# A change to a kernel

A Trainium2 kernel in raw Bass. Each change is traced through the code before it is run; then its result is given, and at the end why.

## The kernel

This version passes the check below. Parts that the changes do not touch are left out, as marked.

~~~python
from contextlib import ExitStack
import concourse.bass as bass
from concourse import mybir
ALU = mybir.AluOpType
ACT = mybir.ActivationFunctionType
F32 = mybir.dt.float32
F32R = mybir.dt.float32r
BF16 = mybir.dt.bfloat16
I32 = mybir.dt.int32
U8 = mybir.dt.uint8
AX_X = mybir.AxisListType.X
P = 128
# ... lines 13 to 19 left out
MAGIC = 12582912.0
def xattn_bitffn_kernel(nc, x, ctx_in, mask, wq, bq, wk, bk, wv, bv, wo, bo, w1, b1, w2, b2, out):
    NB, S, D = x.shape
    S2 = ctx_in.shape[1]
    F = w1.shape[0]
    HD = 32
    HG = P // HD
    G = D // P
    T = S // P
    KD = D // P
    KF = F // P
    U = G * T
    CH = 512
    FC = F // CH
    GK = HG * S2
    SCALE = float(HD) ** -0.5
    assert S == CH and D == CH and GK <= CH and T == G and FC == 4 and KF == 16 and NB > 2
# ... lines 37 to 40 left out
    UP0, GELU0, SQ0, ABS0, QH0, HF0, DOWN0, YOUT0 = 14, 17, 18, 18, 19, 21, 22, 24
    XR = 6
    QR = 6
    TURNS, PROJ, MASK_AT, HIDE_AT, X_AT, CTX_AT, STATS_AT, LN1_AT = {}, {2: ("v", 0, 0)}, {}, {}, {}, {}, {}, {}
    for b in range(1, NB):
# ... lines 46 to 54 left out
        for u, (kind, k) in turns.items():
            TURNS[base + u] = (kind, b, k)
        for u, (kind, g) in proj.items():
            PROJ[base + u] = (kind, b, g)
        MASK_AT[base + 9] = b
        HIDE_AT[base + 11] = b
        for i in range(2):
            STATS_AT[base + stats[i]] = (b, (2 * i, 2 * i + 1))
            LN1_AT.setdefault(base + norm[i], []).append((b, i))
        if b + 1 < NB:
            X_AT[base + (10 if b == 1 else 6)] = b + 1
            CTX_AT[base + 11] = b + 1
# ... lines 67 to 83 stand in the diff
    Y = [("x", 0, 0), ("k", 0, 0)]
    for n in range(NU):
# ... lines 86 to 98 stand in the diff
        k = tile_at(n, DOWN0)
        if k is not None:
            Y.append(("d", k, 0))
    AJ += [("w", NT - 2, 0), ("o", NT - 1, 0), ("w", NT - 1, 0)]
    Y.append(("d", NT - 5, 0))
    YT_N = {use: i for i, use in enumerate(YT)}
    AJ_N = {use: i for i, use in enumerate(AJ)}
    Y_N = {use: i for i, use in enumerate(Y)}
    YT_ACT = {use: i for i, use in enumerate(use for use in YT if use[0] != "k")}
    AJ_ACT = {use: i for i, use in enumerate(use for use in AJ if use[0] in ("q", "k", "o"))}
    with ExitStack() as stack:
        def sb(name, shape, dt=F32):
            return stack.enter_context(nc.sbuf_tensor(name, shape, dt))
# ... lines 112 to 115 left out
        ident = sb("ident", [P, P])
# ... lines 117 to 120 left out
        bv_row = sb("bv_row", [S2, D])
        bo_row = sb("bo_row", [P, D])
        b1_row = sb("b1_row", [P, F])
        b2_row = sb("b2_row", [P, D])
        wq_h = sb("wq_h", [P, KD, D], F32R)
        wq_l = sb("wq_l", [P, KD, D], F32R)
        wo_h = sb("wo_h", [P, KD, D], F32R)
        wo_l = sb("wo_l", [P, KD, D], F32R)
        wk_s = sb("wk_s", [P, KD, D])
        wv_s = sb("wv_s", [P, KD, D])
        w1T = sb("w1T", [P, KD, F], BF16)
        w2T = sb("w2T", [P, KF, D], BF16)
        w_abs = sb("w_abs", [P, 2, 4])
        w_mean = sb("w_mean", [P, 2])
        w_inv = sb("w_inv", [P, 2])
        w_deq = sb("w_deq", [P, 2])
        xn = sb("xn", [P, T, D])
        xnT_h = sb("xnT_h", [P, KD, S], F32R)
        xnT_l = sb("xnT_l", [P, KD, S], F32R)
        ctx_k = sb("ctx_k", [P, D])
# ... lines 141 to 144 left out
        v_s = sb("v_s", [S2, 2, D])
# ... lines 146 to 157 left out
        x2 = sb("x2", [P, XR, D])
        yw = sb("yw", [P, 2, D])
        bn2 = sb("bn2", [P, T, 6])
        mv2 = sb("mv2", [P, T, 2])
        yq = sb("yq", [P, 6, T])
        y_deq = sb("y_deq", [P, 8])
# ... lines 164 to 169 stand in the diff
        q_hT = sb("q_hT", [P, 2, KF, P], BF16)
        ones = q_xT[:, 0, 0:2].rearrange("p k q -> p (k q)").bitcast(F32)
        mask0_in = yw[:].rearrange("p a d -> p (a d)").bitcast(I32)[:, 0:T * S2].rearrange("p (t c) -> p t c", t=T)
        stage = x2[:, 0:T].rearrange("p t d -> p (t d)")
        q_h_tail = xn[:, 0:2].rearrange("p t d -> p (t d)").bitcast(BF16)
        sq_tail = xn[:, 2:4].rearrange("p t d -> p (t d)").bitcast(BF16)
        ps_s = [psum(f"ps_s{i}", [P, CH]) for i in range(HG)]
        ps_t = psum("ps_t", [P, CH])
        ps_a = psum("ps_a", [P, CH])
        ps_z = psum("ps_z", [P, CH])
# ... lines 180 to 186 stand in the diff
            xres_ready x2_ready ln2_part ln2_stats y_sub y_abs y_scales y_magic qx_ready y_math ydeq_ready x2b2_ready
            z_full z_evac gelu_done sq_done h_abs h_scales h_magic qh_ready h_rms hdeq_ready y_full y_evac last_magic qh_last""".split()
        names += [f"piece{p}_in" for p in range(8)] + [f"first{t}_in" for t in range(T)]
        names += [f"res{i}_in" for i in range(XR)] + [f"out{i}" for i in range(XR)]
        names += [f"qxT{i}_in" for i in range(3)] + [f"qhT{i}_in" for i in range(2)]
        s = {n: sem(n) for n in names}
        def wait(eng, name, count):
            if count > 0:
                eng.wait_ge(s[name], count)
        x_v = x.rearrange("b (t p) d -> b p t d", p=P)
        xt_v = x.rearrange("b (t p) d -> b t p d", p=P)
        mask_v = mask.rearrange("b o (t p) k -> (b o) p t k", p=P)
        out_v = out.rearrange("b (t p) d -> b t p d", p=P)
        w1_v = w1.rearrange("(j c p) d -> j p c d", p=P, c=KF // 4)
# ... lines 201 to 207 stand in the diff
        def y_bank(k):
            return ps_t if k >= NT - 4 and k % 2 == 0 else ps_y
        def rounded(k):
            return q_h_tail if k >= NT - 4 and k % 2 else q_h[:]
        def z_bank(j):
            return (ps_z, ps_s[0], ps_s[1])[(j - Z0) % 3] if j > Z0 else ps_z
        def turn_bank(use):
            i = YT_N[use]
            return (ps_t, ps_y, ps_z, ps_s[1], ps_s[2], ps_y)[i] if i < FIRST else ps_y
        def q_bank(a, g):
# ... lines 218 to 227 stand in the diff
            def load_piece(p):
                m, j = divmod(p, 4)
                if m == 0:
                    dst, src = piece_buf[p].rearrange("p (c d) -> p c d", d=D), w1_v[j]
                else:
                    dst, src = piece_buf[p], w2_v[j]
                sp.dma_start(dst, src).then_inc(s[f"piece{p}_in"], 16)
# ... lines 235 to 241 stand in the diff
                wait(sp, "qx_ready", k + 1)
                wait(sp, "z_full", FC * (k - 2))
                sp.dma_start_transpose(q_xT[:, k % 3], q_x[:, k % 2]).then_inc(s[f"qxT{k % 3}_in"], 16)
            def turn_h(k):
                if k == NT - 1:
                    sp.wait_ge(s["qh_last"], 1)
# ... lines 248 to 253 stand in the diff
                wait(sp, "y_evac", k + 1)
                sp.dma_start(out_v[b, t], x2[:, x2_at(k)]).then_inc(s[f"out{x2_at(k)}"], 16)
            def slot(n):
# ... lines 257 to 266 stand in the diff
                    store(k)
                k = tile_at(n, RX0)
                if k is not None:
                    turn_x(k)
                k = tile_at(n, LOAD0)
                if k is not None:
                    load_residual(k)
                k = tile_at(n, QH0)
                if k is not None:
                    turn_h(k)
                if n in MASK_AT:
                    b = MASK_AT[n]
                    wait(sp, "turn_full", YT_N[("k", b, 0)] + 1)
                    sp.dma_start(mask_in, mask_v[b]).then_inc(s["mask_in"], 16)
                if n in X_AT:
                    b = X_AT[n]
                    wait(sp, "turn_full", YT_N[("x", b - 1, 3)] + 1)
                    sp.dma_start(xn[:], x_v[b]).then_inc(s["x_in"], 16)
                if n in CTX_AT:
                    b = CTX_AT[n]
                    wait(sp, "hidden_ready", b)
                    sp.dma_start(ctx_s, ctx_in[b]).then_inc(s["ctx_in"], 16)
            for t in range(T):
                sp.dma_start(xn[:, t], xt_v[0, t]).then_inc(s[f"first{t}_in"], 16)
            sp.dma_start(ctx_s, ctx_in[0]).then_inc(s["ctx_in"], 16)
            sp.dma_start(stage.rearrange("p (k n) -> p k n", k=KD), wq.rearrange("(k p) n -> p k n", p=P)
                         ).then_inc(s["wq_in"], 16)
            sp.dma_start(wk_s[:], wk.rearrange("(k p) n -> p k n", p=P)).then_inc(s["wk_in"], 16)
            sp.dma_start(mask0_in, mask_v[0]).then_inc(s["mask_in"], 16)
            for p in range(4):
                load_piece(p)
            sp.dma_start(wv_s[:], wv.rearrange("(k p) n -> p k n", p=P)).then_inc(s["wv_in"], 16)
            wait(sp, "turn_full", YT_N[("x", 0, 3)] + 1)
            sp.dma_start(xn[:], x_v[1]).then_inc(s["x_in"], 16)
            wait(sp, "turn_full", YT_N[("k", 0, 0)] + 1)
            sp.dma_start(ctx_s, ctx_in[1]).then_inc(s["ctx_in"], 16)
            sp.wait_ge(s["wq_split"], 1)
            sp.dma_start(stage.rearrange("p (k n) -> p k n", k=KD), wo.rearrange("(k p) n -> p k n", p=P)
# ... lines 305 to 310 stand in the diff
            for n in range(NU):
                slot(n)
            turn_x(29)
            store(26)
            turn_x(30)
# ... lines 316 to 324 left out
            for i in range(XR):
                wait(sp, f"out{i}", 16 * len(range((i - 4) % XR, NT, XR)))
        @block.tensor
        def _(pe):
            def wait_free(use):
                kind, a, k = use
                if kind == "x":
                    wait(pe, "xT_low", KD * a + k + 1)
                elif kind == "k":
                    wait(pe, "keyT_ready", a + 1)
# ... lines 335 to 341 stand in the diff
                if YT_N[use] >= FIRST or use[0] == "k":
                    wait_free(Y[Y_N[use] - 1])
                return turn_bank(use)
            def a_bank(use):
                i = AJ_N[use]
                if i >= 1:
                    kind, a, g = AJ[i - 1]
                    if kind == "w":
                        wait(pe, "x2_ready", a + 1)
                    elif kind == "o":
# ... lines 352 to 357 stand in the diff
            def product3(bank, k, kinds):
                for i, (w, m) in enumerate(kinds):
                    last = nc.tensor.matmul(bank, w, m, start=(k == 0 and i == 0), stop=(k == KD - 1 and i == 2))
                return last
            def turn_xn(a, k):
                bank = turn_free(("x", a, k))
                wait(pe, "xn_ready", T * (a + 1))
                for t in range(T):
                    last = nc.tensor.transpose(bank[:, t * P:(t + 1) * P], xn[:, t, k * P:(k + 1) * P], ident[:])
                last.then_inc(s["turn_full"], 1)
            def turn_ctx(a):
                bank = turn_free(("c", a, 0))
                wait(pe, "ctx_in", 16 * (a + 1))
                for k in range(KD):
                    last = nc.tensor.transpose(bank[:, k * S2:(k + 1) * S2], ctx_s[:, k * P:(k + 1) * P],
                                               ident[0:S2, 0:S2])
                last.then_inc(s["turn_full"], 1)
            def turn_keys(a):
                bank = turn_free(("k", a, 0))
                wait(pe, "a_evac", AJ_ACT[("k", a, 0)] + 1)
                for g in range(G):
                    last = nc.tensor.transpose(bank[:, g * S2:(g + 1) * S2], ctx_s[:, g * P:(g + 1) * P],
                                               ident[0:S2, 0:S2])
                last.then_inc(s["turn_full"], 1)
            def project_ctx(a, what, w):
                bank = k_bank(a) if what == "k" and a == 0 else a_bank((what, a, 0))
                wait(pe, "turn_evac", YT_ACT[("c", a, 0)] + 1)
                for k in range(KD):
                    last = nc.tensor.matmul(bank[0:S2, :], ctxT[:, k], w[:, k], start=(k == 0), stop=(k == KD - 1))
                last.then_inc(s["a_full"], 1)
            def project_q(a, g):
                bank = q_bank(a, g) if a == 0 else a_bank(("q", a, g))
                if g == 0:
                    wait(pe, "xT_low", KD * (a + 1))
                for k in range(KD):
                    wh, wl = wq_h[:, k, g * P:(g + 1) * P], wq_l[:, k, g * P:(g + 1) * P]
                    last = product3(bank[:], k, ((wh, xnT_h[:, k]), (wh, xnT_l[:, k]), (wl, xnT_h[:, k])))
                last.then_inc(s["a_full"], 1)
            def scores(k):
# ... lines 397 to 401 left out
                for g in range(G):
                    for i in range(HG):
                        rows = slice(i * HD, (i + 1) * HD)
                        last = nc.tensor.matmul(ps_s[i][:, g * S2:(g + 1) * S2], qT[rows, k % QR, g],
                                                keyT[rows, a % 2, g], start=True, stop=True)
                last.then_inc(s["sc_full"], 1)
            def turn_probs(n):
# ... lines 409 to 412 left out
                for g in range(G):
                    last = nc.tensor.transpose(ps_t[0:S2, g * P:(g + 1) * P], prob[:, n % 3, g * S2:(g + 1) * S2],
                                               ident[:])
                last.then_inc(s["p_full"], 1)
            def attend(k):
                a = k // T
                bank = a_bank(("o", k, 0))
                wait(pe, "v_ready", a + 1)
                wait(pe, "p_evac", G * k + HG)
                for g in range(G):
                    for i in range(HG):
                        h = g * HG + i
                        last = nc.tensor.matmul(bank[i * HD:(i + 1) * HD, g * P:(g + 1) * P],
                                                v_s[:, a % 2, h * HD:(h + 1) * HD], probT[0:S2, i, g],
                                                start=True, stop=True)
                last.then_inc(s["a_full"], 1)
            def project_out(k):
                bank = a_bank(("w", k, 0))
                if k == 0:
                    pe.wait_ge(s["wo_split"], 1)
                for g in range(KD):
                    oh, ol = oT_h[:, k % 2, g], oT_l[:, k % 2, g]
                    last = product3(bank[:], g, ((oh, wo_h[:, g]), (oh, wo_l[:, g]), (ol, wo_h[:, g])))
                last.then_inc(s["a_full"], 1)
# ... lines 437 to 443 stand in the diff
                else:
                    wait(pe, "z_evac", j - 2)
                    if j <= Z0 + 2:
                        pe.wait_ge(s["exp_done"], NU)
                if c == 0:
                    wait(pe, f"qxT{k % 3}_in", 16 * (k // 3 + 1))
                bank = z_bank(j)
                for i in range(KD):
                    last = nc.tensor.matmul(bank[:], q_xT[:, k % 3, i], w1T[:, i, c * CH:(c + 1) * CH],
                                            start=(i == 0), stop=(i == KD - 1))
                last.then_inc(s["z_full"], 1)
# ... lines 455 to 461 stand in the diff
                        wait(pe, "p_evac", NU)
                        wait(pe, "y_evac", k - 1)
                    wait(pe, f"qhT{k % 2}_in", 16 * (k // 2 + 1))
                for f in range(8 * half, 8 * half + 8):
# ... lines 466 to 491 stand in the diff
                k = tile_at(n, ATT0)
# ... lines 493 to 501 stand in the diff
                    scores(n // G)
                if n in PROJ:
                    kind, b, g = PROJ[n]
                    if kind == "q":
                        project_q(b, g)
                    else:
                        if kind == "v" and b == 0:
                            pe.wait_ge(s["wv_in"], 16)
                        project_ctx(b, kind, wk_s if kind == "k" else wv_s)
# ... lines 511 to 518 stand in the diff
                        turn_xn(b, k)
                    elif kind == "c":
                        turn_ctx(b)
                    else:
                        turn_keys(b)
                for half in range(2):
                    k = tile_at(n, DOWN0 + half)
                    if k is not None:
                        ffn_down(k, half)
            def keep_busy(times):
                for _ in range(times):
                    nc.tensor.transpose(ps_s[0][:, 0:P], ident[:], ident[:])
            def first_q(w, m, i):
                for k in range(KD):
                    last = nc.tensor.matmul(ps_a[:], w[:, k, 0:P], m[:, k], start=(i == 0 and k == 0),
                                            stop=(i == 2 and k == KD - 1))
                return last
# ... lines 536 to 544 left out
            pe.wait_ge(s["xT_low"], KD)
            first_q(wq_h, xnT_l, 1)
            pe.wait_ge(s["wk_in"], 16)
            project_ctx(0, "k", wk_s)
            pe.wait_ge(s["wq_split"], 1)
            first_q(wq_l, xnT_h, 2).then_inc(s["a_full"], 1)
# ... lines 551 to 557 stand in the diff
            ffn_up(28, 2)
            ffn_up(28, 3)
            project_out(30)
            turn_probs(NU - 2)
            ffn_up(29, 0)
# ... lines 563 to 578 left out
        def _(act):
            def evac_turn(use):
                kind, a, k = use
                wait(act, "turn_full", YT_N[use] + 1)
                bank = turn_bank(use)
                if kind == "x":
                    nc.scalar.copy(xnT_h[:, k], bank[:]).then_inc(s["turn_evac"], 1)
                else:
                    nc.scalar.copy(ctxT[:], bank[:, 0:KD * S2].rearrange("p (k c) -> p k c", k=KD)
                                   ).then_inc(s["turn_evac"], 1)
            def evac_probs(n):
                k, i = divmod(n, G)
                if i == 0 and k > 0:
                    wait(act, "a_full", AJ_N[("o", k - 1, 0)] + 1)
# ... lines 593 to 595 left out
            def evac_q(a, g):
                wait(act, "a_full", AJ_N[("q", a, g)] + 1)
                first = T * a % QR
                whole = min(T, QR - first)
                last = nc.scalar.activation(qT[:, first:first + whole, g],
                                            q_bank(a, g)[:, 0:whole * P].rearrange("p (t q) -> p t q", q=P),
                                            ACT.Identity, bias=bq_col[:, g:g + 1], scale=SCALE)
                if whole < T:
                    last = nc.scalar.activation(qT[:, 0:T - whole, g],
                                                ps_a[:, whole * P:CH].rearrange("p (t q) -> p t q", q=P),
                                                ACT.Identity, bias=bq_col[:, g:g + 1], scale=SCALE)
                last.then_inc(s["a_evac"], 1)
            def evac_o(k):
                wait(act, "a_full", AJ_N[("o", k, 0)] + 1)
                nc.scalar.copy(oT_h[:, k % 2], ps_a[:].rearrange("p (g q) -> p g q", g=G)).then_inc(s["a_evac"], 1)
            def evac_keys(a):
                wait(act, "a_full", AJ_N[("k", a, 0)] + 1)
                nc.scalar.copy(ctx_s, k_bank(a)[0:S2, :]).then_inc(s["a_evac"], 1)
            def exps(n):
                wait(act, "sc_max", n + 1)
                wait(act, "p_full", n - 2)
                for g in range(G):
                    last = nc.scalar.activation(prob[:, n % 3, g * S2:(g + 1) * S2],
                                                ps_s[n % HG][:, g * S2:(g + 1) * S2], ACT.Exp,
                                                bias=nmax[:, n % 4, g:g + 1], accum_out=psums[:, n % 4, g:g + 1])
                last.then_inc(s["exp_done"], 1)
            def gelu(k):
                wait(act, "z_evac", FC * (k + 1))
                nc.scalar.activation(hid[:, k % 2], hid[:, k % 2], ACT.Gelu).then_inc(s["gelu_done"], 1)
            def square_h(k):
# ... lines 626 to 628 left out
                elif k > 0:
                    wait(act, f"qhT{(k - 1) % 2}_in", 16 * ((k - 1) // 2 + 1))
                nc.scalar.activation(sq_tail if k >= NT - 4 else q_h[:], hid[:, k % 2], ACT.Square, accum_out=hs[:, 0, k % T:k % T + 1]
                                     ).then_inc(s["sq_done"], 1)
            def sum_abs(p):
                act.wait_ge(s[f"piece{p}_in"], 16)
                wait(act, "abs_act", SUM_ACT.index(p))
# ... lines 636 to 653 stand in the diff
                    evac_q(*PROJ[n - 1][1:])
                if n - 1 in TURNS and TURNS[n - 1][0] != "k":
                    evac_turn(TURNS[n - 1])
                if n > 0:
                    exps(n - 1)
                k = tile_at(n, ATT0)
                if k is not None:
# ... lines 661 to 668 stand in the diff
                if n in PROJ and PROJ[n][0] == "k" and n % G == 2:
                    evac_keys(PROJ[n][1])
                if n in PROJ and PROJ[n][0] == "q" and n % G == 2:
                    evac_q(*PROJ[n][1:])
                k = tile_at(n, SQ0)
                if k is not None:
# ... lines 675 to 678 left out
                if k is not None:
# ... lines 680 to 707 left out
        def _(dve):
            v = nc.vector
            def xT_low(a, k):
                wait(dve, "turn_evac", YT_ACT[("x", a, k)] + 1)
                v.tensor_tensor(xnT_l[:, k], turn_bank(("x", a, k))[:], xnT_h[:, k].bitcast(F32), ALU.subtract
                                ).then_inc(s["xT_low"], 1)
            def oT_low(k):
                wait(dve, "a_evac", AJ_ACT[("o", k, 0)] + 1)
                v.tensor_tensor(oT_l[:, k % 2], ps_a[:].rearrange("p (g q) -> p g q", g=G),
                                oT_h[:, k % 2].bitcast(F32), ALU.subtract).then_inc(s["oT_low"], 1)
            def add_bv(a):
                if a == 0:
                    dve.wait_ge(s["bv_in"], 16)
                wait(dve, "a_full", AJ_N[("v", a, 0)] + 1)
                v.tensor_tensor(v_s[:, a % 2], ps_a[0:S2, :], bv_row[:], ALU.add).then_inc(s["v_ready"], 1)
            def add_bk(a):
                wait(dve, "turn_full", YT_N[("k", a, 0)] + 1)
                v.tensor_tensor(keyT[:, a % 2],
                                turn_bank(("k", a, 0))[:, 0:G * S2].rearrange("p (g c) -> p g c", g=G),
                                bk_col[:].unsqueeze(2).to_broadcast([P, G, S2]), ALU.add
                                ).then_inc(s["keyT_ready"], 1)
            def ln1_stats(a, t):
                if a == 0:
                    dve.wait_ge(s[f"first{t}_in"], 16)
# ... lines 732 to 739 left out
            def softmax_max(n):
                k, i = divmod(n, G)
# ... lines 742 to 748 left out
                v.tensor_reduce(out=nmax[:, n % 4], in_=sc, op=ALU.max, axis=AX_X, negate=True
# ... lines 750 to 753 left out
            def residual(k):
                wait(dve, "xres_ready", k + 1)
                wait(dve, "a_full", AJ_N[("w", k, 0)] + 1)
                v.tensor_tensor(x2[:, x2_at(k)], ps_a[:], x2[:, x2_at(k)], ALU.add).then_inc(s["x2_ready"], 1)
# ... lines 758 to 763 left out
            def ln2_scales(k):
# ... lines 765 to 770 left out
                v.tensor_reduce(out=yq[:, 0, t:t + 1], in_=yw[:, k % 2], op=ALU.max, axis=AX_X,
                                apply_absolute_value=True).then_inc(s["y_abs"], 1)
                wait(dve, "y_abs", k + 1)
                v.tensor_scalar(yq[:, 1, t:t + 1], yq[:, 0, t:t + 1], Y_FLOOR, 1.0 / QMAX, ALU.max, ALU.mult
                                ).then_inc(s["y_scales"], 1)
# ... lines 776 to 781 stand in the diff
                wait(dve, "z_full", FC * k + c + 1)
                v.scalar_tensor_tensor(hid[:, k % 2, c * CH:(c + 1) * CH], z_bank(FC * k + c)[:],
                                       y_deq[:, k % 8:k % 8 + 1], b1_row[:, c * CH:(c + 1) * CH], ALU.mult, ALU.add
                                       ).then_inc(s["z_evac"], 1)
            def h_scale(k):
                t = k % T
                wait(dve, "gelu_done", k + 1)
                v.tensor_reduce(out=hs[:, 3, t:t + 1], in_=hid[:, k % 2], op=ALU.max, axis=AX_X,
                                apply_absolute_value=True).then_inc(s["h_abs"], 1)
                wait(dve, "h_abs", k + 1)
                v.tensor_scalar(hs[:, 4, t:t + 1], hs[:, 3, t:t + 1], H_FLOOR, 1.0 / QMAX, ALU.max, ALU.mult
# ... lines 793 to 795 left out
            def evac_down(k):
# ... lines 797 to 799 left out
                v.scalar_tensor_tensor(x2[:, x2_at(k)], y_bank(k)[:], h_deq[:, k % T:k % T + 1], x2[:, x2_at(k)], ALU.mult,
                                       ALU.add).then_inc(s["y_evac"], 1)
            def round_last(k):
                t = k % T
                wait(dve, "h_scales", 2 * k + 2)
                wait(dve, "sq_done", k + 1)
                v.tensor_scalar(hid[:, k % 2], hid[:, k % 2], hs[:, 5, t:t + 1], MAGIC, ALU.mult, ALU.add
                                ).then_inc(s["last_magic"], 1)
# ... lines 808 to 816 stand in the diff
                                ).then_inc(s["w_stats"], 1)
                dve.wait_ge(s["w_stats"], 4 * m + 2)
                v.reciprocal(w_inv[:, m:m + 1], w_mean[:, m:m + 1]).then_inc(s["w_stats"], 1)
                v.tensor_scalar(w_deq[:, m:m + 1], w_mean[:, m:m + 1], 1.0 / QMAX, None, ALU.mult
                                ).then_inc(s["w_stats"], 1)
                dve.wait_ge(s["w_stats"], 4 * m + 4)
            def sum_abs(p):
                dve.wait_ge(s[f"piece{p}_in"], 16)
# ... lines 825 to 843 stand in the diff
                    src = ps_y[:].rearrange("p (c d) -> p c d", c=4)
                v.tensor_scalar(dst, src, -MAGIC, None, ALU.add).then_inc(s["wT_dve"], 1)
            def slot(n):
                k = tile_at(n, RES0)
                if k is not None:
# ... lines 849 to 852 left out
                if k is not None and (n in PROJ or n not in TURNS):
                    oT_low(k)
                k = tile_at(n, YOUT0)
                if k is not None:
                    evac_down(k)
# ... lines 858 to 865 stand in the diff
                    add_bk(TURNS[n - 1][1])
                if n % G:
# ... lines 868 to 883 stand in the diff
                                    ALU.subtract).then_inc(s["wo_split"], 1)
                if n in SUM_DVE_AT:
                    sum_abs(SUM_DVE_AT[n])
                k = tile_at(n, ABS0)
                if k is not None:
                    h_scale(k)
                k = tile_at(n, LN20)
                if k is not None:
                    ln2_stats(k)
                k = tile_at(n, SC20)
                if k is not None:
# ... lines 895 to 904 left out
            for half in range(2):
                dve.wait_ge(s["ln1_math"], 3 * half + 3)
                for t in (2 * half, 2 * half + 1):
                    v.tensor_scalar(xn[:, t], xn[:, t], ln1[:, 2, t:t + 1], ln1[:, 1, t:t + 1], ALU.add, ALU.mult
                                    ).then_inc(s["xn_ready"], 1)
            dve.wait_ge(s["bias_col_in"], 32)
            v.tensor_scalar(bq_col[:], bq_col[:], SCALE, None, ALU.mult).then_inc(s["bias_ready"], 1)
            for k in range(KD):
                xT_low(0, k)
            dve.wait_ge(s["wq_high"], 1)
            v.tensor_tensor(wq_l[:], stage.rearrange("p (k n) -> p k n", k=KD), wq_h[:].bitcast(F32), ALU.subtract
                            ).then_inc(s["wq_split"], 1)
            hide(0, mask0_in)
# ... lines 918 to 924 stand in the diff
                slot(n)
            evac_down(26)
            oT_low(30)
            invert_sums(NU - 2)
            evac_up(28, 2)
# ... lines 930 to 958 left out
        def _(pool):
            gp = nc.gpsimd
            def ln1_factors(a, lo, hi, done):
                wait(pool, "ln1_stats", T * a + hi)
                gp.tensor_scalar(ln1[:, 0, lo:hi], mv1[:, lo:hi, 1], LN_EPS, 1.0, ALU.add, ALU.mult
# ... lines 964 to 967 left out
                gp.tensor_scalar(ln1[:, 2, lo:hi], mv1[:, lo:hi, 0], -1.0, 0.0, ALU.mult, ALU.add
                                 ).then_inc(s["ln1_math"], 1)
                wait(pool, "ln1_math", done + 3)
            def ln1_apply(tiles):
                for t in tiles:
                    gp.tensor_scalar(xn[:, t], xn[:, t], ln1[:, 2, t:t + 1], ln1[:, 1, t:t + 1], ALU.add, ALU.mult
                                     ).then_inc(s["xn_ready"], 1)
            def add_bo(k):
                wait(pool, f"res{x2_at(k)}_in", 16 * (k // XR + 1))
                gp.tensor_tensor(x2[:, x2_at(k)], x2[:, x2_at(k)], bo_row[:], ALU.add).then_inc(s["xres_ready"], 1)
            def round_x(k):
                t = k % T
                wait(pool, "y_scales", 2 * k + 2)
                gp.tensor_scalar(yw[:, k % 2], yw[:, k % 2], yq[:, 2, t:t + 1], MAGIC, ALU.mult, ALU.add
                                 ).then_inc(s["y_magic"], 1)
                wait(pool, "y_magic", k + 1)
                if k >= 2:
                    wait(pool, f"qxT{(k - 2) % 3}_in", 16 * ((k - 2) // 3 + 1))
                gp.tensor_scalar(q_x[:, k % 2], yw[:, k % 2], 1.0, -MAGIC, ALU.mult, ALU.add
                                 ).then_inc(s["qx_ready"], 1)
            def y_factor(k):
                t = k % T
                wait(pool, "ln2_stats", k + 1)
                gp.tensor_scalar(yq[:, 3, t:t + 1], mv2[:, t, 1:2], 1.0 + RMS_EPS, RMS_EPS * LN_EPS, ALU.mult, ALU.add
# ... lines 992 to 996 left out
                gp.tensor_tensor(yq[:, 5, t:t + 1], yq[:, 4, t:t + 1], yq[:, 0, t:t + 1], ALU.mult
                                 ).then_inc(s["y_math"], 1)
                wait(pool, "y_math", 3 * k + 3)
                gp.tensor_scalar(y_deq[:, k % 8:k % 8 + 1], yq[:, 5, t:t + 1], QUANT_FLOOR, w_deq[:, 0:1], ALU.max,
                                 ALU.mult).then_inc(s["ydeq_ready"], 1)
            def add_b2(k):
                wait(pool, "y_sub", k + 1)
                gp.tensor_tensor(x2[:, x2_at(k)], x2[:, x2_at(k)], b2_row[:], ALU.add).then_inc(s["x2b2_ready"], 1)
            def normalize(n):
                wait(pool, "inv_ready", n + 1)
                pr = prob[:, n % 3].rearrange("p (h c) -> p h c", h=HG)
                gp.tensor_tensor(pr, pr, pinv[:, n % 4].unsqueeze(2).to_broadcast([P, HG, S2]), ALU.mult
                                 ).then_inc(s["prob_ready"], 1)
            def round_h(k):
# ... lines 1011 to 1013 left out
                gp.tensor_scalar(hid[:, k % 2], hid[:, k % 2], hs[:, 5, t:t + 1], MAGIC, ALU.mult, ALU.add
                                 ).then_inc(s["h_magic"], 1)
                wait(pool, "h_magic", k + 1)
                if k == NT - 4:
                    wait(pool, f"qhT{(k - 1) % 2}_in", 16 * ((k - 1) // 2 + 1))
                if k > NT - 4:
                    wait(pool, f"qhT{k % 2}_in", 16 * (k // 2))
                gp.tensor_scalar(rounded(k), hid[:, k % 2], 1.0, -MAGIC, ALU.mult, ALU.add).then_inc(s["qh_ready"], 1)
            def h_factor(k):
# ... lines 1023 to 1026 left out
                gp.tensor_scalar(hs[:, 1, t:t + 1], hs[:, 0, t:t + 1], 1.0 / F, RMS_EPS, ALU.mult, ALU.add
# ... lines 1028 to 1030 left out
                                 ).then_inc(s["h_rms"], 1)
                wait(pool, "h_rms", 3 * k + 2)
                gp.tensor_tensor(hs[:, 6, t:t + 1], hs[:, 3, t:t + 1], hs[:, 2, t:t + 1], ALU.mult
                                 ).then_inc(s["h_rms"], 1)
                wait(pool, "h_rms", 3 * k + 3)
# ... lines 1036 to 1050 stand in the diff
                k = tile_at(n, QH0)
                if k is not None:
                    round_h(k)
                k = tile_at(n, RX0)
                if k is not None:
                    round_x(k)
                    y_factor(k)
# ... lines 1058 to 1065 stand in the diff
                k = tile_at(n, BO0)
                if k is not None:
                    if k == 0:
                        pool.wait_ge(s["bias_in"], 48)
                    add_bo(k)
                for b, half in LN1_AT.get(n, ()):
# ... lines 1072 to 1074 left out
            gp.memset(ident[:], 0.0).then_inc(s["consts_pool"], 1)
            pool.wait_ge(s["consts_pool"], 1)
            gp.affine_select(out=ident[:], in_=ident[:], compare_op=ALU.not_equal, fill=1.0, base=0,
                             pattern=[[-1, P]], channel_multiplier=1).then_inc(s["consts_pool"], 1)
            gp.memset(neg_half[:], -0.5).then_inc(s["consts_pool"], 1)
            gp.memset(ones, 1.0).then_inc(s["consts_pool"], 1)
# ... lines 1081 to 1084 left out
            gp.tensor_copy(wq_h[:], stage.rearrange("p (k n) -> p k n", k=KD)).then_inc(s["wq_high"], 1)
            round_piece(0)
# ... lines 1087 to 1110 left out
def kernel(**inputs):
# ... lines 1112 to 1117 left out
    for name in _INS:
        a = _np.ascontiguousarray(inputs[name])
        arrays[f"in_{name}_dram"] = a
        args.append(nc.dram_tensor(f"in_{name}_dram", a.shape, _mybir.dt.from_np(a.dtype), kind="ExternalInput").ap())
    for i, (shape, dtype) in enumerate(_OUTS):
        dt = _mybir.dt.from_np(_np.dtype(dtype))
        args.append(nc.dram_tensor(f"out_{i}_dram", shape, dt, kind="ExternalOutput").ap())
# ... lines 1125 to 1127 left out
~~~

## The check

Each version is built for the chip and then run in the instruction-level simulator with its race detector on. The run must end, and the outputs must be finite and agree with the reference within bounds. A version can fail by a data race, a semaphore race, a deadlock, NaN or inf, wrong values, a read of memory that it has not written, or a refusal by the build. The simulator fills memory that was never written with NaN and refuses most reads of bytes that still belong to an earlier tile. The race detector takes semaphore waits and drains, with what follows from them, as order. Queue order serves between TensorE's matmuls and transposes, except in the row-tile case below; on another engine it does not order a compute instruction's write after an earlier compute instruction's read, whatever the distance. It also counts as data races, when nothing orders them, two engines on one PSUM bank and 32-partition quadrant, reads included; two matmuls from different row tiles of one tiling mode into one bank and quadrant; and two Pool instructions in which different Q7 cores both read or both write the same 16 partitions, the cores being counted from each operand's start partition. A wait on an engine's compute instruction covers its earlier compute instructions. Most reads of SBUF or PSUM bytes last written under another tensor's name are refused, padding included.

## Change 1, to the kernel above

~~~diff
--- before.py
+++ after.py
@@ -67,17 +67,15 @@
     def tile_at(n, first):
         k, r = divmod(n - first, FC)
         return k if r == 0 and 0 <= k < NT else None
-    TURN = (0, 1, 2, 3, 5, 6, 7, 4)
-    TURN_AT = (1, 2, 4, 5, 9, 10, 12, 13)
-    ROUND_DVE_AT = {0: 1, 8: 6}
-    ROUND_POOL_AT = {1: (2,), 3: (3,), 7: (5,), 9: (7,), 11: (4,)}
-    ROUND_DVE = (1, 6)
-    ROUND_POOL = (0, 2, 3, 5, 7, 4)
+    ROUND = (0, 1, 2, 3, 5, 7, 4, 6)
+    ROUND_AT = {0: 1, 2: 2, 4: 3, 8: 5, 10: 7, 12: 4, 14: 6}
+    QUARTERS = [(p, q) for p in ROUND for q in range(4)]
+    QUARTER_AT = {2 + i: (2 * i, 2 * i + 1) for i in range(12)}
+    QUARTER_AT.update({14 + i: (24 + i,) for i in range(8)})
     SUM_ACT = (0, 2, 4, 6)
     SUM_ACT_AT = {2: 4, 4: 6}
     SUM_DVE_AT = {3: 5, 5: 7}
     TOTAL_AT = 6
-    SCALES_AT = 6
     YT = [("c", 0, 0), ("x", 0, 0), ("x", 0, 1), ("x", 0, 2), ("x", 0, 3), ("k", 0, 0)]
     FIRST = len(YT)
     AJ = [("k", 0, 0)] + [("q", 0, g) for g in range(G)]
@@ -86,13 +84,15 @@
         k = tile_at(n, ATT0)
         if k is not None:
             AJ.append(("o", k, 0))
+        if n == TOTAL_AT:
+            AJ.append(("t", 1, 0))
         if n in PROJ:
             AJ.append(PROJ[n])
         k = tile_at(n, WO0)
         if k is not None:
             AJ.append(("w", k, 0))
-        if n in TURN_AT:
-            Y += [("m", TURN_AT.index(n), 1), ("m", TURN_AT.index(n), 3)]
+        if n in QUARTER_AT:
+            Y.append(("m", QUARTER_AT[n][-1], 0))
         if n in TURNS:
             YT.append(TURNS[n])
             Y.append(TURNS[n])
@@ -164,6 +164,7 @@
         q_x = sb("q_x", [P, 2, D], BF16)
         q_xT = sb("q_xT", [P, 3, KD, P], BF16)
         hid = sb("hid", [P, 2, F])
+        piece6 = sb("piece6", [P, F])
         hs = sb("hs", [P, 7, T])
         h_deq = sb("h_deq", [P, T])
         q_h = sb("q_h", [P, F], BF16)
@@ -180,7 +181,7 @@
         ps_y = psum("ps_y", [P, CH])
         names = """wq_in wk_in wv_in wo_in wq_high wq_split wo_high wo_split bias_in bv_in
             bias_col_in x_in ctx_in mask_in consts_pool consts_dve bias_ready
-            abs_act abs_dve w_sum w_stats w_round_dve w_round_pool w_ready_dve w_ready_pool wT_full wT_act wT_dve
+            abs_act abs_dve w_sum w_stats w_magic w_rounded wT_full wT_act wT_dve
             ln1_part ln1_stats ln1_math xn_ready hidden_ready
             p_full p_evac turn_full turn_evac xT_low keyT_ready a_full a_evac v_ready oT_low
             sc_full sc_masked sc_max exp_done inv_ready prob_ready
@@ -201,7 +202,11 @@
         w2_v = w2.rearrange("(j p) f -> j p f", p=P)
         raw2 = [w2T[:, 8 * i:8 * i + 8].rearrange("p k d -> p (k d)").bitcast(F32) for i in range(2)]
         raw_h = q_hT[:].rearrange("p a k q -> p (a k q)").bitcast(F32)
-        piece_buf = (hid[:, 0], hid[:, 1], raw2[0], raw2[1], raw_h, stage, hid[:, 0], hid[:, 1])
+        piece_buf = (hid[:, 0], hid[:, 1], raw2[0], raw2[1], raw_h, stage, piece6[:], hid[:, 0])
+        def quarter_bank(i):
+            return ps_z if i < 24 and i % 2 == 0 else ps_y
+        def turned(p):
+            return QUARTERS.index((p, 3)) + 1
         def x2_at(k):
             return (k + 4) % XR
         Z0 = NU - UP0
@@ -218,10 +223,6 @@
             return (ps_a, ps_s[3], ps_s[1], ps_s[2])[g] if a == 0 else ps_a
         def k_bank(a):
             return ps_t if a == 0 else ps_a
-        def ready(p):
-            if p in ROUND_DVE:
-                return "w_ready_dve", ROUND_DVE.index(p) + 1
-            return "w_ready_pool", ROUND_POOL.index(p) + 1
         block = stack.enter_context(nc.Block())
         @block.sync
         def _(sp):
@@ -235,7 +236,7 @@
             def load_residual(k):
                 b, t = divmod(k, T)
                 if k == 2:
-                    sp.wait_ge(s["wT_full"], 4 * (TURN.index(5) + 1))
+                    sp.wait_ge(s["wT_full"], turned(5))
                 wait(sp, f"out{x2_at(k)}", 16 * (k // XR))
                 sp.dma_start(x2[:, x2_at(k)], xt_v[b, t]).then_inc(s[f"res{x2_at(k)}_in"], 16)
             def turn_x(k):
@@ -248,6 +249,8 @@
                 else:
                     wait(sp, "qh_ready", k + 1)
                 wait(sp, "y_full", k - 1)
+                if k == 0:
+                    sp.wait_ge(s["wT_full"], turned(4))
                 sp.dma_start_transpose(q_hT[:, k % 2], rounded(k)).then_inc(s[f"qhT{k % 2}_in"], 16)
             def store(k):
                 b, t = divmod(k, T)
@@ -257,10 +260,8 @@
                 if n == 2:
                     sp.wait_ge(s["wo_split"], 1)
                     load_piece(5)
-                    sp.wait_ge(s["wT_full"], 4)
-                    load_piece(6)
                 if n == 3:
-                    sp.wait_ge(s["wT_full"], 8)
+                    sp.wait_ge(s["wT_full"], turned(0))
                     load_piece(7)
                 k = tile_at(n, YOUT0)
                 if k is not None:
@@ -305,6 +306,7 @@
                          ).then_inc(s["wo_in"], 16)
             sp.dma_start(bv_row[:], bv.rearrange("(a d) -> a d", a=1).to_broadcast([S2, D])).then_inc(s["bv_in"], 16)
             load_piece(4)
+            load_piece(6)
             for v, dst in ((bo, bo_row), (b1, b1_row), (b2, b2_row)):
                 sp.dma_start(dst[:], v.rearrange("(a d) -> a d", a=1).to_broadcast([P, v.shape[0]])
                              ).then_inc(s["bias_in"], 16)
@@ -335,7 +337,7 @@
                 elif kind == "c":
                     wait(pe, "turn_evac", YT_ACT[use] + 1)
                 elif kind == "m":
-                    wait(pe, "wT_dve", 2 * a + k // 2 + 1)
+                    wait(pe, "wT_dve", a // 2 + 1 if a < 24 else a - 11)
                 else:
                     wait(pe, "y_evac", a + 1)
             def turn_free(use):
@@ -352,6 +354,8 @@
                         wait(pe, "oT_low", a + 1)
                     elif kind == "v":
                         wait(pe, "v_ready", a + 1)
+                    elif kind == "t":
+                        pe.wait_ge(s["w_stats"], 5)
                     else:
                         wait(pe, "a_evac", AJ_ACT[AJ[i - 1]] + 1)
                 return ps_a
@@ -437,7 +441,7 @@
             def ffn_up(k, c):
                 j = FC * k + c
                 if j == 0:
-                    pe.wait_ge(s["wT_act"], 16)
+                    pe.wait_ge(s["wT_act"], 12)
                     pe.wait_ge(s["wT_dve"], 8)
                 if j <= Z0:
                     wait(pe, "z_evac", j)
@@ -455,7 +459,7 @@
             def ffn_down(k, half):
                 if half == 0:
                     if k == 0:
-                        pe.wait_ge(s["wT_dve"], 16)
+                        pe.wait_ge(s["wT_dve"], 20)
                     if k < NT - 4:
                         wait_free(Y[Y_N[("d", k, 0)] - 1])
                     else:
@@ -466,26 +470,23 @@
                     last = nc.tensor.matmul(y_bank(k)[:], q_hT[:, k % 2, f], w2T[:, f], start=(f == 0), stop=(f == KF - 1))
                 if half == 1:
                     last.then_inc(s["y_full"], 1)
-            def total_weights(m):
+            def total_weights(m, bank):
                 pe.wait_ge(s["abs_act"], 2 * (m + 1))
                 pe.wait_ge(s["abs_dve"], 2 * (m + 1))
-                wait(pe, "xT_low", 2)
-                wait(pe, "wT_act", 8 * m)
-                nc.tensor.matmul(ps_z[:, 0:4], ones, w_abs[:, m], start=True, stop=True).then_inc(s["w_sum"], 1)
-            def turn_piece(j, quarters):
-                p = TURN[j]
-                wait(pe, *ready(p))
-                for q in quarters:
-                    if q % 2 == 0:
-                        wait(pe, "wT_act", 2 * j + q // 2)
-                        bank = ps_z
-                    else:
-                        wait_free(Y[Y_N[("m", j, q)] - 1])
-                        bank = ps_y
-                    for c in range(4):
-                        col = c * D + q * P if p < 4 else (4 * q + c) * P
-                        last = nc.tensor.transpose(bank[:, c * P:(c + 1) * P], piece_buf[p][:, col:col + P], ident[:])
-                    last.then_inc(s["wT_full"], 1)
+                nc.tensor.matmul(bank[:, 0:4], ones, w_abs[:, m], start=True, stop=True).then_inc(s["w_sum"], 1)
+            def turn_quarter(i):
+                p, q = QUARTERS[i]
+                wait(pe, "w_rounded", ROUND.index(p) + 1)
+                if quarter_bank(i) is ps_z:
+                    pe.wait_ge(s["w_stats"], 1)
+                    wait(pe, "wT_act", i // 2)
+                else:
+                    wait_free(Y[Y_N[("m", i, 0)] - 1])
+                for c in range(4):
+                    col = c * D + q * P if p < 4 else (4 * q + c) * P
+                    last = nc.tensor.transpose(quarter_bank(i)[:, c * P:(c + 1) * P], piece_buf[p][:, col:col + P],
+                                               ident[:])
+                last.then_inc(s["wT_full"], 1)
             def slot(n):
                 if n >= LAG:
                     turn_probs(n - LAG)
@@ -493,9 +494,9 @@
                 if k is not None:
                     attend(k)
                 if n == TOTAL_AT:
-                    total_weights(1)
-                if n in TURN_AT:
-                    turn_piece(TURN_AT.index(n), (0, 1))
+                    total_weights(1, a_bank(("t", 1, 0)))
+                for i in QUARTER_AT.get(n, ()):
+                    turn_quarter(i)
                 if n >= UP0:
                     ffn_up((n - UP0) // FC, (n - UP0) % FC)
                 if n % G == 0:
@@ -511,8 +512,6 @@
                 k = tile_at(n, WO0)
                 if k is not None:
                     project_out(k)
-                if n in TURN_AT:
-                    turn_piece(TURN_AT.index(n), (2, 3))
                 if n in TURNS:
                     kind, b, k = TURNS[n]
                     if kind == "x":
@@ -551,7 +550,8 @@
             turn_keys(0)
             for g in range(1, G):
                 project_q(0, g)
-            total_weights(0)
+            wait(pe, "xT_low", 2)
+            total_weights(0, ps_z)
             for n in range(NU):
                 slot(n)
             turn_probs(NU - 3)
@@ -636,18 +636,17 @@
                 m, j = divmod(p, 4)
                 nc.scalar.activation(q_h[:], piece_buf[p], ACT.Abs, accum_out=w_abs[:, m, j:j + 1]
                                      ).then_inc(s["abs_act"], 1)
-            def evac_piece(j, q):
-                m, r = divmod(TURN[j], 4)
-                act.wait_ge(s["wT_full"], 4 * j + q + 1)
-                if m == 0:
+            def evac_quarter(i):
+                p, q = QUARTERS[i]
+                r = p % 4
+                act.wait_ge(s["wT_full"], i + 1)
+                if p < 4:
                     dst, src = w1T[:, q, r * CH:(r + 1) * CH], ps_z[:]
                 else:
                     dst = w2T[:, 4 * q:4 * q + 4, r * P:(r + 1) * P]
                     src = ps_z[:].rearrange("p (c d) -> p c d", c=4)
                 nc.scalar.activation(dst, src, ACT.Copy, bias=-MAGIC).then_inc(s["wT_act"], 1)
             def slot(n):
-                if n - 1 in TURN_AT:
-                    evac_piece(TURN_AT.index(n - 1), 2)
                 if n - 1 in PROJ and PROJ[n - 1][0] == "k" and n % G != 3:
                     evac_keys(PROJ[n - 1][1])
                 if n - 1 in PROJ and PROJ[n - 1][0] == "q" and n % G != 3:
@@ -661,8 +660,8 @@
                     evac_o(k)
                 if n >= LAG:
                     evac_probs(n - LAG)
-                if n in TURN_AT:
-                    evac_piece(TURN_AT.index(n), 0)
+                if n in QUARTER_AT and n < UP0:
+                    evac_quarter(QUARTER_AT[n][0])
                 if n == 1:
                     act.wait_ge(s["wo_in"], 16)
                     nc.scalar.copy(wo_h[:], stage.rearrange("p (k n) -> p k n", k=KD)).then_inc(s["wo_high"], 1)
@@ -776,6 +775,8 @@
                 wait(dve, "y_scales", 2 * k + 1)
                 v.reciprocal(yq[:, 2, t:t + 1], yq[:, 1, t:t + 1]).then_inc(s["y_scales"], 1)
             def evac_up(k, c):
+                if k == 0 and c == 0:
+                    dve.wait_ge(s["wT_full"], turned(7))
                 if c == 0:
                     wait(dve, "qh_ready", k - 1)
                     wait(dve, "ydeq_ready", k + 1)
@@ -808,9 +809,9 @@
                 wait(dve, "last_magic", 1)
                 wait(dve, f"qhT{k % 2}_in", 16 * (k // 2))
                 v.tensor_scalar(rounded(k), hid[:, k % 2], -MAGIC, None, ALU.add).then_inc(s["qh_last"], 1)
-            def weight_scales(m):
+            def weight_scales(m, bank):
                 dve.wait_ge(s["w_sum"], m + 1)
-                v.tensor_reduce(out=w_mean[:, m:m + 1], in_=ps_z[:, 0:4], op=ALU.add, axis=AX_X
+                v.tensor_reduce(out=w_mean[:, m:m + 1], in_=bank[:, 0:4], op=ALU.add, axis=AX_X
                                 ).then_inc(s["w_stats"], 1)
                 dve.wait_ge(s["w_stats"], 4 * m + 1)
                 v.tensor_scalar(w_mean[:, m:m + 1], w_mean[:, m:m + 1], 1.0 / (D * F), QUANT_FLOOR, ALU.mult, ALU.max
@@ -825,19 +826,11 @@
                 m, j = divmod(p, 4)
                 v.tensor_reduce(out=w_abs[:, m, j:j + 1], in_=piece_buf[p], op=ALU.add, axis=AX_X,
                                 apply_absolute_value=True).then_inc(s["abs_dve"], 1)
-            def round_piece(p):
-                m, i = p // 4, ROUND_DVE.index(p)
-                piece = piece_buf[p]
-                dve.wait_ge(s[f"piece{p}_in"], 16)
-                v.tensor_scalar(piece, piece, w_inv[:, m:m + 1], MAGIC, ALU.mult, ALU.add
-                                ).then_inc(s["w_round_dve"], 1)
-                dve.wait_ge(s["w_round_dve"], i + 1)
-                v.tensor_scalar(piece, piece, MAGIC + 1.0, MAGIC - 1.0, ALU.min, ALU.max
-                                ).then_inc(s["w_ready_dve"], 1)
-            def evac_piece(j, q):
-                m, r = divmod(TURN[j], 4)
-                dve.wait_ge(s["wT_full"], 4 * j + q + 1)
-                if m == 0:
+            def evac_quarter(i):
+                p, q = QUARTERS[i]
+                r = p % 4
+                dve.wait_ge(s["wT_full"], i + 1)
+                if p < 4:
                     dst, src = w1T[:, q, r * CH:(r + 1) * CH], ps_y[:]
                 else:
                     dst = w2T[:, 4 * q:4 * q + 4, r * P:(r + 1) * P]
@@ -858,8 +851,6 @@
                 k = tile_at(n, LOW0)
                 if k is not None and n not in PROJ and n in TURNS:
                     oT_low(k)
-                if n - 1 in TURN_AT:
-                    evac_piece(TURN_AT.index(n - 1), 3)
                 if n - 1 in PROJ and PROJ[n - 1][0] == "v":
                     add_bv(PROJ[n - 1][1])
                 if n - 1 in TURNS and TURNS[n - 1][0] == "k":
@@ -868,16 +859,14 @@
                     softmax_max(n)
                 if n - 1 in TURNS and TURNS[n - 1][0] == "x":
                     xT_low(*TURNS[n - 1][1:])
-                if n == SCALES_AT:
-                    weight_scales(1)
+                if n == TOTAL_AT:
+                    weight_scales(1, ps_a)
                 if n >= UP0:
                     evac_up((n - UP0) // FC, (n - UP0) % FC)
-                if n in TURN_AT:
-                    evac_piece(TURN_AT.index(n), 1)
+                if n in QUARTER_AT:
+                    evac_quarter(QUARTER_AT[n][-1])
                 if n % G == 0:
                     softmax_max(n)
-                if n in ROUND_DVE_AT:
-                    round_piece(ROUND_DVE_AT[n])
                 if n == 1:
                     dve.wait_ge(s["wo_high"], 1)
                     v.tensor_tensor(wo_l[:], stage.rearrange("p (k n) -> p k n", k=KD), wo_h[:].bitcast(F32),
@@ -918,7 +907,7 @@
             sum_abs(1)
             add_bk(0)
             sum_abs(3)
-            weight_scales(0)
+            weight_scales(0, ps_z)
             for n in range(NU):
                 if n == UP0:
                     dve.wait_ge(s["bias_in"], 48)
@@ -1036,15 +1025,15 @@
                 gp.tensor_scalar(h_deq[:, t:t + 1], hs[:, 6, t:t + 1], QUANT_FLOOR, w_deq[:, 1:2], ALU.max, ALU.mult
                                  ).then_inc(s["hdeq_ready"], 1)
             def round_piece(p):
-                m, i = p // 4, ROUND_POOL.index(p)
+                m, i = p // 4, ROUND.index(p)
                 piece = piece_buf[p]
                 pool.wait_ge(s["w_stats"], 4 * m + 4)
                 pool.wait_ge(s[f"piece{p}_in"], 16)
                 gp.tensor_scalar(piece, piece, w_inv[:, m:m + 1], MAGIC, ALU.mult, ALU.add
-                                 ).then_inc(s["w_round_pool"], 1)
-                pool.wait_ge(s["w_round_pool"], i + 1)
+                                 ).then_inc(s["w_magic"], 1)
+                pool.wait_ge(s["w_magic"], i + 1)
                 gp.tensor_scalar(piece, piece, MAGIC + 1.0, MAGIC - 1.0, ALU.min, ALU.max
-                                 ).then_inc(s["w_ready_pool"], 1)
+                                 ).then_inc(s["w_rounded"], 1)
             def slot(n):
                 if n > 1:
                     normalize(n - 2)
@@ -1058,8 +1047,8 @@
                 k = tile_at(n, HF0)
                 if k is not None:
                     h_factor(k)
-                for p in ROUND_POOL_AT.get(n, ()):
-                    round_piece(p)
+                if n in ROUND_AT:
+                    round_piece(ROUND_AT[n])
                 k = tile_at(n, B20)
                 if k is not None:
                     add_b2(k)
~~~

### Trace

1. Hunks in order.
 - Turn tables: `ROUND`, `ROUND_AT`, `QUARTERS`, `QUARTER_AT` replace `TURN_AT` and the DVE rounding tables. `SCALES_AT` goes.
 - `AJ` gains `("t", 1, 0)` at n = 6, and `Y` gets one "m" entry per quarter slot.
 - New SBUF tensor `piece6` [P, F] fp32, 8192 bytes per partition.
 - Semaphores: `w_magic` and `w_rounded` replace four names.
 - `piece_buf`: piece 6 moves to `piece6`, piece 7 to `hid[:, 0]`. `quarter_bank` and `turned` are new, `ready` goes.
 - SP: `load_residual(2)`, `turn_h(0)` and the piece 6 and 7 loads get new waits or places.
 - PE: the "m" and "t" waits, the `ffn_up`/`ffn_down` counts, `total_weights(m, bank)`, `turn_quarter`.
 - ACT and DVE: `evac_quarter`, `weight_scales(m, bank)`; DVE `round_piece` is removed.
 - Pool: all rounding of the weight pieces runs there.

2. Quarter indices. `QUARTER_AT` gives slot 2 → (0,1), slot 7 → (10,11), slot 13 → (22,23), slot 14 → (24,), slot 21 → (31,). Even quarters below 24 use `ps_z` and are evacuated by ACT, 12 in all. Odd ones below 24 plus 24..31 use `ps_y` and DVE, 12 + 8 = 20. `ffn_up` waits `wT_act` 12 and `wT_dve` 8: w1T is quarters 0..15, so 8 on each side, and the 12 also frees `ps_z`. `ffn_down` waits `wT_dve` 20. These counts agree.

3. Is `ps_y` freed at the right count? "m" waits `a // 2 + 1 if a < 24 else a - 11`. For a = 1 that is 1, a = 23 gives 12, a = 24 gives 13, a = 31 gives 20. Each is the DVE ordinal of that quarter. In the PE slot, quarters precede `TURNS` and `ffn_down`, and `Y` is appended in that order.

4. Is `ps_z` safe at quarter 0? Its previous use is `total_weights(0, ps_z)`, read by the first DVE reduce, which increments `w_stats` to 1. `turn_quarter` has `pe.wait_ge(s["w_stats"], 1)`. For quarter 2 it waits `wT_act` 1, the evacuation of quarter 0. Closed by those two lines.

5. Buffer reuse. Piece 7 goes into `hid[:, 0]` after `turned(0)` = 4, when piece 0's four quarters have been transposed. `evac_up(0, 0)` writes `hid[:, 0]` after `turned(7)` = 24, since (7, 3) is index 23. `raw_h` shares `q_hT`, and `turn_h(0)` waits `turned(4)` = 28. `stage` shares x2, and `load_residual(2)` waits `turned(5)` = 20. Piece 6 has its own buffer, loaded by DMA before its Abs and its rounding read it. Nothing here is left unordered.

6. Rounding. `round_piece(0)` is in the Pool prologue; `ROUND_AT` covers 1, 2, 3, 5, 7, 4, 6. `w_magic` and `w_rounded` each rise once per piece in `ROUND` order, and PE waits `ROUND.index(p) + 1`. Piece 5 at Pool slot 8 needs `w_stats` 8, produced by `weight_scales(1, ps_a)` at DVE slot 6. The counts match.

7. Space. `piece6` adds 8192 bytes. The printed tensors come to 178104 bytes before it, but `qT`, `keyT`, `prob`, `probT`, `oT_h`, `oT_l` and others are declared in left-out lines, and S2 is not printed. The total cannot be formed, so a build refusal stays possible but unshown.

8. The new `ps_a` use. In `slot`, `attend(k)` comes first, then `total_weights(1, a_bank(("t", 1, 0)))`, then PROJ. `AJ` is built in the same order. `a_bank` looks at `AJ[i - 1]`, and for the use after "t" it runs `pe.wait_ge(s["w_stats"], 5)`, the first DVE reduce of m = 1. Bank handover is right: DVE waits `w_sum` 2, reduces `ps_a[:, 0:4]`, and raises `w_stats` to 5. `AJ_ACT` filters on "q", "k", "o", so `a_evac` counts are not shifted.

9. Are the `a_full` counts shifted? `AJ_N = {use: i for i, use in enumerate(AJ)}` is not filtered, and "t" is now inside it. Every consumer waits `AJ_N[...] + 1`: `evac_q`, `evac_o`, `evac_keys`, `add_bv`, `residual`, `evac_probs`. That formula needs one `a_full` increment per AJ entry. The incrementers are `project_ctx`, `project_q`, `first_q` (third call), `attend` and `project_out`. The matmul in `total_weights` ends `.then_inc(s["w_sum"], 1)` and nothing else.

10. By hand at the start: AJ[0] = ("k",0,0) raises `a_full` to 1 and `evac_keys(0)` waits 1. ("q",0,0) raises it to 2 and its evacuation waits 2. ("q",0,3) is index 4, count 5. ("v",0,0) at n = 2 is index 5 if no "o" comes earlier, and `add_bv` waits one more than that index. All match up to slot 6.

11. Past "t": let "t" have index i. Before it `a_full` reaches i, and "t" leaves it at i. The next use u has index i + 1; PE issues it after `w_stats` 5, and `a_full` becomes i + 1. The consumer of u waits `AJ_N[u] + 1` = i + 2. Only the PE use after u, index i + 2, could supply that increment. Its `a_bank` first waits for u to be consumed: `a_evac` for q or k, `oT_low` for o (itself behind `a_evac`), `v_ready` for v, `x2_ready` for w. That consumer is the blocked instruction.

12. Can anything break the cycle? No other line increments `a_full`, and each branch of `a_bank` for a real use waits on ACT or DVE work gated by `a_full`. Which kind u is depends on left-out tables, but every kind closes the same loop. Two uses do follow, because NB > 2 gives later tiles with "o" and "w" entries. The loop does not depend on timing.

13. Weighing. The quarter counts, buffer reuse and bank handover hold on the printed lines. The certain fault is the unfiltered `AJ_N`: from slot 6 on, `a_full` is one short of every wait. PE then waits for ACT or DVE and they wait for PE, before any output can be wrong. A build refusal over the 8 KiB would be met earlier but rests on unseen sizes. The forecast is a deadlock.

Verdict before the run: it deadlocks (chance of passing: 3 in 100).

### Result

The version deadlocked.

~~~text
DeadlockException: Deadlock detected!
simulate(): machine quiescent with 19 timeline(s) still parked — deadlock:
  core 0 I-5243: parked on SemWait { wait: SyncWait { sync_type: semaphore, id: 137, ant_name: Some("a_full"), wait_mode: sem_ge_imm, wait_value: Some(10), wait_reg: None }, receive_overhead_ns: 8 }
  core 0 I-6768: parked on SemWait { wait: SyncWait { sync_type: semaphore, id: 137, ant_name: Some("a_full"), wait_mode: sem_ge_imm, wait_value: Some(9), wait_reg: None }, receive_overhead_ns: 7 }
  core 0 I-763: parked on SemWait { wait: SyncWait { sync_type: semaphore, id: 139, ant_name: Some("v_ready"), wait_mode: sem_ge_imm, wait_value: Some(2), wait_reg: None }, receive_overhead_ns: 12 }
[cut]
~~~

## Trying a fix

Steps 9 and 11 found it. With `"t"` at index 7, ("v", 1, 0) at index 8 needs `a_full` 9, the next use 10; PE likely waits `v_ready` 2 in `a_bank`. The message is cut. The `"t"` matmul must supply its own `a_full` count, which serves every waiter.

~~~diff
--- before.py
+++ after.py
@@ -474,5 +474,6 @@
                 pe.wait_ge(s["abs_act"], 2 * (m + 1))
                 pe.wait_ge(s["abs_dve"], 2 * (m + 1))
-                nc.tensor.matmul(bank[:, 0:4], ones, w_abs[:, m], start=True, stop=True).then_inc(s["w_sum"], 1)
+                nc.tensor.matmul(bank[:, 0:4], ones, w_abs[:, m], start=True, stop=True
+                                 ).then_inc(s["w_sum" if m == 0 else "a_full"], 1)
             def turn_quarter(i):
                 p, q = QUARTERS[i]
@@ -811,5 +812,8 @@
                 v.tensor_scalar(rounded(k), hid[:, k % 2], -MAGIC, None, ALU.add).then_inc(s["qh_last"], 1)
             def weight_scales(m, bank):
-                dve.wait_ge(s["w_sum"], m + 1)
+                if m == 0:
+                    dve.wait_ge(s["w_sum"], 1)
+                else:
+                    wait(dve, "a_full", AJ_N[("t", m, 0)] + 1)
                 v.tensor_reduce(out=w_mean[:, m:m + 1], in_=bank[:, 0:4], op=ALU.add, axis=AX_X
                                 ).then_inc(s["w_stats"], 1)
~~~

Each `AJ` entry now raises `a_full` once, so `AJ_N[...] + 1` holds again on both sides of "t". DVE still waits for the matmul before it reads `ps_a`, and `w_stats` 5 still frees the bank. No space is added. The remaining risk is a race or a blocked wait after slot 6 that the deadlock hid, in SP's wait for `turned(5)` for instance; the printed orders show none. Chance of passing: 86 in 100.

The patched version passed the check.

The run bears out the cause: with the `"t"` matmul raising `a_full` and DVE waiting on that count, the check passes; the patched version was not run on a chip. It cures the fault, and no overlap or part of the change is given up, since DVE waits for the same matmul as before. Index 7, and ("v", 1, 0) at index 8, rest on left-out tables, so those positions stay likely.

## Why change 1 failed

The rule comes from the code: consumers wait for `AJ_N[use] + 1` on `a_full`, so each entry of the unfiltered `AJ` owes one `a_full` increment. Before the change `total_weights(1)` used `ps_z` and had no `AJ` entry, so index and count agreed. A chip would hang too (not run): the Trainium skill, "Debugging Trainium Hangs", lists unsatisfiable semaphore waits as a cause.

The trace in hindsight. Steps 9 and 11 decided it, and they hold. Recounted: the 12 and 20 evacuations, the `turned` values 4, 20, 24 and 28, and the first `AJ` indices.

Step 12 left the kind of the use after "t" open because the tables are not printed; ("v", 1, 0) is likely. Step 7 left space open; the program reached the simulator, so the 8192 bytes fit. The patched version changes only the semaphore that the second total's matmul raises and the DVE wait for it, and it passes.

To carry over. When a change adds an entry to a list whose index serves as a semaphore count, check that the new entry's instruction increments that semaphore, or that the count filters the entry out.
